# A change to a kernel

A Trainium2 kernel in raw Bass. Each change is traced through the code before it is run; then its result is given, and at the end why.

## The inputs

From the reference program:

~~~python
kernel_name = 'mk_conv_seq_d2_conv_nchw192_914bc8'
~~~

The reference program's inputs, by name, type and shape:

~~~text
x: float32 [8, 192, 64, 64]
L0_conv_ln_w: float32 [192]
L0_conv_ln_b: float32 [192]
L0_conv_in_proj_w: float32 [384, 192]
L0_conv_conv_w: float32 [192, 1, 3, 3]
L0_conv_conv_b: float32 [192]
L0_conv_x_proj_w: float32 [4, 20, 192]
L0_conv_dt_proj_w: float32 [4, 192, 12]
L0_conv_dt_proj_b: float32 [4, 192]
L0_conv_A_log: float32 [4, 192, 4]
L0_conv_Ds: float32 [4, 192]
L0_conv_out_norm_w: float32 [192]
L0_conv_out_norm_b: float32 [192]
L0_conv_out_proj_w: float32 [192, 192]
L1_conv_g_w: float32 [96, 192]
L1_conv_g_b: float32 [96]
L1_conv_theta_w: float32 [96, 192]
L1_conv_theta_b: float32 [96]
L1_conv_phi_w: float32 [96, 192]
L1_conv_phi_b: float32 [96]
L1_conv_W_w: float32 [192, 96]
L1_conv_W_b: float32 [192]
~~~

## The kernel

This version passes the check below. Parts that the changes do not touch are left out, as marked.

~~~python
from contextlib import ExitStack
import numpy as np
import concourse.bass as bass
from concourse import mybir
F32 = mybir.dt.float32
F32R = mybir.dt.float32r
ALU = mybir.AluOpType
ACT = mybir.ActivationFunctionType
AX = mybir.AxisListType
B, C, HH, WW = 8, 192, 64, 64
L = HH * WW
P = 128
R = C - P
NS, RANK, K = 4, 12, 4
O = 96
T = 512
NCH = L // T
RPC = T // WW
NX = RANK + 2 * NS
NT = NS + NS // 2
NP = NT // 2
LO = 32
ORDER = (0, 2, 1, 3)
EV = 2 * NCH
STORE = (3, 5, 7, 9, 11, 13, 14, 15)
ONE = NX + 2 * NS
PW = WW + 2
G = K * NCH
MT = L // P
MP = MT // 2
NU = 4 * NCH
ALOG_MAX = 85.0
V_LNW, V_LNB, V_CB, V_DS, V_ONW, V_ONB, V_WB = 0, 2, 4, 6, 14, 16, 18
V_A, V_TAP, V_TB, V_PB, NV = 20, 44, 62, 63, 64
def build(nc, nb, x, vec, w_in, w_x, w_dt, sel, fold, ident, w_out, w_att, gb, w_w, out):
# ... lines 36 to 38 left out
    with ctx:
        def sb(name, shape, dt=F32, where=ctx):
            return where.enter_context(nc.sbuf_tensor(name, shape, dt))
        def sem(name):
            return ctx.enter_context(nc.semaphore(name))
        pad0 = sb("pad0", [P, PW * PW])
# ... lines 45 to 67 left out
        phh = sb("phh", [O + 1, L], F32R, where=kx)
        phl = sb("phl", [O + 1, L], F32R, where=kx)
# ... lines 70 to 85 left out
        avg = sb("avg", [P, P])
# ... lines 87 to 92 left out
        Y = [pad0, gate[:, 1]]
        def chunk(t, c, order, lo=0, hi=P):
            if order == 0:
                return t[lo:hi, bass.ds(c * T, T)].rearrange("p (a b) -> p a b", b=WW)
            return t[lo:hi, 0:L].rearrange("p (h w) -> p w h", w=WW)[:, bass.ds(c * RPC, RPC), :]
        def flat(ap):
            return ap.rearrange("p (a b) -> p a b", b=WW)
        vx = ExitStack()
        gth = sb("gth", [P, MT, O + 1], F32R, where=vx)
        gtl = sb("gtl", [P, MT, O + 1], F32R, where=vx)
        thf = sb("thf", [O, T], where=vx)
        thc = [[sb(f"thc{q}{i}", [O + 1, T], F32R, where=vx) for i in range(2)] for q in range(2)]
        mx = sb("mx", [P, 4, NU // 4], where=vx)
        xa = sb("xa", [P, 2, T], where=vx)
        xb = sb("xb", [P, 2, T], where=vx)
        fa = sb("fa", [P, 2, T], where=vx)
        lnx = ExitStack()
        da = sb("da", [P, T], where=lnx)
        db = sb("db", [R, T], where=lnx)
        sqa = sb("sqa", [P, T], where=lnx)
        sqb = sb("sqb", [P, T], where=lnx)
        lnv = sb("lnv", [P, T], where=lnx)
        rstd = sb("rstd", [P, T], where=lnx)
        na = sb("na", [P, T], where=lnx)
        nb_ = sb("nb", [P, T], where=lnx)
        oa = sb("oa", [P, T], where=lnx)
        ob = sb("ob", [P, T], where=lnx)
        yt = sb("yt", [P, 2, T], where=lnx)
        phf = sb("phf", [O, T], where=lnx)
        zs = sb("zs", [P, 2, T], where=lnx)
        cs = sb("cs", [P, 2, T], where=lnx)
        tapw = sb("tapw", [P, 6, P], where=lnx)
        lnx.close()
        vx.close()
        scx = ExitStack()
        xd = sb("xd", [P, T], where=scx)
        xhl = [sb(f"xhl{i}", [P, T], F32R, where=scx) for i in range(2)]
        za = sb("za", [P, 2, T], where=scx)
        ze = sb("ze", [P, 2, T], where=scx)
        dt = [sb(f"dt{i}", [P, 2, T], where=scx) for i in range(2)]
        du = sb("du", [P, 2, T], where=scx)
        bs = [sb(f"bs{i}", [P, NP, 2, T], where=scx) for i in range(2)]
        dbu = sb("dbu", [P, NP, 2, T], where=scx)
        h = sb("h", [P, NT, T], where=scx)
        hc = sb("hc", [P, NP, 2, T], where=scx)
        scx.close()
        ps = ctx.enter_context(nc.psum_tensor("ps", [P, 8, T], F32))
        rden = nc.dram_tensor("rden", [T], F32, kind="Internal").ap()
        ct = nc.dram_tensor("ct", [4 * NS, L], F32, kind="Internal").ap()
        rows = [nc.dram_tensor(f"rows{i}", [NS, T], F32, kind="Internal").ap() for i in range(2)]
        s_load = sem("s_load")
        stage_done = sem("stage_done")
        mark = sem("mark")
        stages = 2
        def barrier(eng, b, n):
            eng.sem_inc(mark, 1)
            eng.drain().then_inc(stage_done, 1)
            eng.wait_ge(stage_done, b * (5 * stages) + (5 * (n + 1) + 5))
            eng.sem_inc(mark, 1)
        S = {n: sem(n) for n in (
            "pads_set", "rows_zero", "row_one", "xb_zero", "bias_row", "consts_set", "dsum_set", "borders_set", "scan_set", "att_set", "thc_set", "mx_link",
            "x_loaded0", "x_loaded1", "x_free", "mean_ready", "dev_ready", "sq_ready", "var_ready", "rstd_ready",
            "norm_ready", "z_ready", "xc_ready", "zs_ready", "gate_ready", "tap_ready",
# ... lines 156 to 165 left out
        LOADS = [(vecs[:, :], vec), (foldw[:, R:P], fold), (eye[:, :], ident), (wo0[:, R:C], w_out[0:P, 0:P]), (wo0[:, 0:R], w_out[0:P, P:C]),
# ... lines 167 to 186 left out
        NL = 16 * len(LOADS)
        def run_chunks(eng, b, body):
            def place(at):
                if not 0 <= at < G:
                    return None
                k, n = ORDER[at // NCH], at % NCH
                return k, n if k < 2 else NCH - 1 - n
            for at in range(G):
                body(at, at % 2, b * G + at, place(at - 1), place(at), place(at + 1), place(at + 2))
        def run_project(eng, step, early=None):
            step(0, 0, "np")
            step(1, 1, "np")
            step(2, 0, "npc")
            with eng.Fori(0, (NCH - 4) // 2) as cc:
                for e in range(2):
                    step(cc * 2 + (3 + e), (3 + e) % 2, "npcu")
            step(NCH - 1, 1, "pcu")
            for n, which in ((0, "cu"), (1, "cu"), (2, "u")):
                if early:
                    early(n)
                step(NCH + n, n % 2, which)
        def run_mix(eng, step):
            step(-1, 1, "n")
            step(0, 0, "np")
            with eng.Fori(0, (NCH - 4) // 2) as cc:
                for e in range(2):
                    step(cc * 2 + (1 + e), (1 + e) % 2, "np")
            step(NCH - 3, 1, "np")
            step(NCH - 2, 0, "np")
            step(NCH - 1, 1, "p")
        def run_attend(eng, attend):
            attend(0, 0, False, True)
            with eng.Fori(0, (NCH - 2) // 2) as cc:
                for e in range(2):
                    attend(cc * 2 + (1 + e), (1 + e) % 2, True, True)
            attend(NCH - 1, 1, True, False)
        TOPS = [0] + [2] * 4 + [3] * 8 + [0] * 3
        FIRST_TOP = [sum(TOPS[:m]) for m in range(MP)]
        assert sum(TOPS) == NU
        LAG = 2
        DEN_AT, RB_AT, WY_AT, WR_AT = 5, 8, 10, 12
        @block.sync
        def _(sp):
# ... lines 230 to 234 left out
            def load(im, i, c, q):
                sp.wait_ge(S["x_free"], i + 1)
                sl = bass.ds(c * T, T)
                sp.dma_start(xa[:, q, :], xr[im, 0:P, sl]).then_inc(S[f"x_loaded{q}"], 16)
                sp.dma_start(xb[0:R, q, :], xr[im, P:C, sl]).then_inc(S[f"x_loaded{q}"], 16)
            for q in range(2):
                load(0, q, q, q)
            with sp.Fori(0, nb) as b:
# ... lines 243 to 249 left out
                def body(at, par, g, before, now, nxt, after):
# ... lines 251 to 254 left out
                    else:
# ... lines 256 to 258 left out
                        src = xsf[m:m + NS, bass.ds(c * T, T)]
                    sp.wait_ge(S["dbu_ready"], g * NP + 1)
                    sp.dma_start(rows[par], src).then_inc(S["rows_saved"], 16)
                    sp.wait_ge(S["rows_saved"], g * 16 + 32)
                    whole = rows[par].rearrange("n t -> (n t)").unsqueeze(0).to_broadcast([P, NS * T])
                    sp.dma_start(bs[par][:, 0:2, :, :].rearrange("p q e t -> p (q e t)"), whole).then_inc(S[f"b_loaded{par}"], 16)
                    for half in range(2):
                        part = rows[par].rearrange("(e w) t -> w e t", w=2)[half:half + 1].to_broadcast([R, 2, T])
                        sp.dma_start(bs[par][half * R:half * R + R, 2, :, :], part).then_inc(S[f"b_loaded{par}"], 16)
                    if at in STORE:
                        sp.wait_ge(S["xlo_ready"], b * EV + (at + 2))
# ... lines 270 to 272 left out
                    if at >= EV:
                        if at == EV:
                            sp.wait_ge(S["c_stored0"], b * 32 + 32)
                            sp.wait_ge(S["c_stored1"], b * (32 * 7) + 32 * 7)
                        sp.wait_ge(S["cbc_ready"], g * NP + 1)
                        for m, row in ((0, RANK + NS), (2 * NS, R + RANK + NS)):
                            m += NS * (k // 2)
                            src = ct[m:m + NS, :].rearrange("r (h w) -> r h w", w=WW)[:, :, c * RPC:(c + 1) * RPC]
                            dst = xhl[par][row:row + NS, :].bitcast(F32).rearrange("p (h w) -> p h w", w=RPC)
                            sp.dma_start(dst, src).then_inc(S[f"c_loaded{par}"], 16)
                run_chunks(sp, b, body)
                barrier(sp, b, 0)
                with sp.Fori(0, NCH // 2) as cc:
                    for q in range(2):
                        load(b, (b * 2 + 1) * NCH + cc * 2 + q, cc * 2 + q, q)
                barrier(sp, b, 1)
                for q in range(2):
                    load((b + 1) % nb, (b * 2 + 2) * NCH + q, q, q)
                def store(c):
                    sp.wait_ge(S["fin_ready"], (b * NCH + c) * 2 + 4)
                    sl = bass.ds(c * T, T)
                    sp.dma_start(outr[b, 0:P, sl], fa[:, 0, :]).then_inc(S["out_stored"], 16)
                    sp.dma_start(outr[b, P:C, sl], fa[0:R, 1, :]).then_inc(S["out_stored"], 16)
                def attend(c, par, before, nxt):
                    i = b * NCH + c
# ... lines 298 to 312 left out
                store(NCH - 1)
            sp.wait_ge(S["out_stored"], nb * (32 * NCH) + 32)
            for q in range(2):
                sp.wait_ge(S[f"x_loaded{q}"], nb * (32 * NCH) + 32)
        @block.tensor
        def _(pe):
# ... lines 319 to 322 left out
            barrier(pe, 0, -1)
            def mean_of(bank, a, r, s):
                mm(ps[:, bank, :], avg[:, :], a, start=True, stop=False)
                mm(ps[:, bank, :], avg[:, :], r, start=False, stop=True).then_inc(S[s], 1)
            def first_mean(q, im):
                pe.wait_ge(S[f"x_loaded{q}"], im * (32 * NCH) + 32)
                pe.wait_ge(S["xb_zero"], im + 1)
                mean_of(0, xa[:, q, :], xb[:, q, :], "mean_ready")
            def first_var(im):
                pe.wait_ge(S["sq_ready"], im * (4 * NCH) + 2)
                mean_of(1, sqa[:, :], sqb[:, :], "var_ready")
            pe.wait_ge(S["rows_zero"], 2)
            pe.wait_ge(S["row_one"], 1)
            first_mean(0, 0)
            first_var(0)
            first_mean(1, 0)
            with pe.Fori(0, nb) as b:
                def two(bank, part):
                    w0 = slice(part * P, part * P + P)
                    mm(ps[:, bank, :], win0[:, w0], na[:, :], start=True, stop=False)
                    return mm(ps[:, bank, :], win1[:, w0], nb_[:, :], start=False, stop=True)
                def remainder(c):
                    if isinstance(c, int) and c == 0:
                        pe.wait_ge(S["tapw_ready"], b * 19 + 19)
                        pe.sem_inc(mark, 1)
                    pe.wait_ge(S["rem_free"], (b * NCH + c) + 1)
                    for j in range(6):
                        src = padi[1][:, bass.ds(c * RPC + j // 2, RPC), 2 * (j % 2):2 * (j % 2) + WW]
                        m = mm(flat(ps[:, 5, :]), tapw[:, j, :], src, start=(j == 0), stop=(j == 5))
                    m.then_inc(S["rem_ready"], 1)
# ... lines 353 to 373 left out
                def xdbl(k, c, e):
                    pe.wait_ge(S["xlo_ready"], e + 1)
                    w = slice((k // 2) * P, (k // 2) * P + P)
                    mm(ps[:, 0, :], wx0[:, w], u[:, 0, c * T:(c + 1) * T], start=True, stop=False)
                    mm(ps[:, 0, :], wx1[:, w], u[:, 1, c * T:(c + 1) * T], start=False, stop=True)\
                        .then_inc(S["xdbl_ready"], 1)
                def dtproj(k, c, at, g):
                    if at < EV:
                        pe.wait_ge(S["xd_ready"], b * EV + (at + 1))
                    elif at == EV:
                        pe.wait_ge(S["xs_ready"], b * NCH + NCH)
                    pe.wait_ge(S["dt_ready"], g + 1)
                    hi = P if at < EV else R
                    src = xd[:, :] if at < EV else xsf[0:R, c * T:(c + 1) * T]
                    for r in range(2):
                        m = mm(ps[:, 6 + r, :], wdt[0:hi, (2 * k + r) * P:(2 * k + r + 1) * P], src, start=True, stop=True)
                    m.then_inc(S["dtpre_ready"], 1)
                def spread(q, k, c, at, g):
                    pe.wait_ge(S["hc_ready"], g * NP + (q + 3))
                    if q == 0 and at < EV:
                        pe.wait_ge(S["xlo_ready"], b * EV + (at + 2))
                    if q == 0 and at >= EV:
                        pe.wait_ge(S[f"c_loaded{at % 2}"], b * (32 * NCH) + 32 * ((at - EV) // 2 + 1))
                    for e in range(2):
                        j = 2 * q + e
                        src = flat(xhl[at % 2][:, :]) if at < EV else xhl[at % 2][:, :].rearrange("p (h w) -> p w h", w=RPC)
                        m = mm(flat(ps[:, 4 + e, :]), selr[:, j * P:(j + 1) * P], src, start=True, stop=True)
                    m.then_inc(S["cbc_ready"], 1)
                def sum_first(k, c, g):
                    pe.wait_ge(S["y1_added"], g + 1)
                    pe.sem_inc(mark, 1)
                    y = chunk((u[:, 0] if k == 0 else pad0), c, k % 2)
                    mm(flat(ps[:, 1, :]), (skip0 if k == 0 else eye)[:, :], y, start=True, stop=False)
                    pe.wait_ge(S["hc_ready"], g * NP + 4)
                    for e in range(2):
                        m = mm(ps[:, 1, :], eye[:, :], hc[:, 0, e, :], start=False, stop=False)
                    m.then_inc(S["summed"], 1)
                def old_col(c, g):
                    pe.wait_ge(S["y1_added" if g is None else "y0_added"], b * G + (EV + 1) if g is None else g + 1)
                    mm(flat(ps[:, 1, :]), eye[:, :], chunk(pad0, c, 1), start=True, stop=False)
                def add_col(g):
                    pe.wait_ge(S["hc_ready"], g * NP + 4)
                    for e in range(2):
                        m = mm(ps[:, 1, :], eye[:, :], hc[:, 0, e, :], start=False, stop=False)
                    m.then_inc(S["summed"], 1)
                def old_rest_col(c, g):
                    pe.wait_ge(S["y1_added"], g + 1)
                    mm(ps[:, 0, :], eye1[R:P, :], ycol[R:P, c * T:(c + 1) * T], start=True, stop=False)
                def rest_col(k, g):
                    if k == 1:
                        pe.wait_ge(S["y1_added"], g + 1)
                    pe.wait_ge(S["hc_ready"], g * NP + 6)
                    for e in range(2):
                        m = mm(ps[:, 0, :], foldw[:, :], hc[:, 2, e, :], start=(k == 1 and e == 0), stop=(e == 1))
                    m.then_inc(S["summed"], 1)
                def sum_second(g):
                    pe.wait_ge(S["hc_ready"], g * NP + 5)
                    for e in range(2):
                        m = mm(ps[:, 1, :], eye[:, :], hc[:, 1, e, :], start=False, stop=(e == 1))
                    m.then_inc(S["summed"], 1)
                def sum_rest(k, c, g):
                    pe.wait_ge(S["y0_added"], g + 2)
                    y = chunk((u[:, 1] if k == 0 else gate[:, 1]), c, k % 2)
                    mm(flat(ps[:, 1, :]), (skip1 if k == 0 else eye1)[:, :], y, start=True, stop=False)
                    pe.wait_ge(S["hc_ready"], g * NP + 6)
                    for e in range(2):
                        m = mm(ps[:, 1, :], foldw[:, :], hc[:, 2, e, :], start=False, stop=(e == 1))
                    m.then_inc(S["summed"], 1)
# ... lines 442 to 472 left out
                def early(n):
                    if n == 0:
                        pe.wait_ge(S["u_ready"], b * NCH + 2)
                        pe.sem_inc(mark, 1)
                        xdbl(0, 0, b * EV)
                        dtproj(0, 0, 0, g_0)
                    elif n == 1:
                        pe.wait_ge(S["u_ready"], b * NCH + 3)
                        pe.sem_inc(mark, 1)
                        xdbl(0, 1, b * EV + 1)
# ... lines 483 to 492 left out
                def theta_of(xa_, xb_):
                    mm(ps[0:O, 7, :], wa0[:, 0:O], xa_, start=True, stop=False)
                    mm(ps[0:O, 7, :], wa1[0:R, 0:O], xb_, start=False, stop=True).then_inc(S["theta_ready"], 1)
                def top(j, i, par, t, m, bank):
                    if j == 0:
                        pe.wait_ge(S["thh_ready"], i + 1)
                    pe.wait_ge(S["top_read"], i * NU + (j + 1))
                    mm(ps[:, bank, :], thc[par][0][0:O, t * P:(t + 1) * P], phh[0:O, bass.ds(m * T, T)],
                       start=True, stop=True).then_inc(S["top_ready"], 1)
                def early_top(c, t):
                    m = c - 1
                    if t == 0:
                        pe.wait_ge(S["phh_ready"], i_0 + c)
                        pe.wait_ge(S["thh_ready"], i_0 + 1)
                    pe.wait_ge(S["top_read"], i_0 * NU + m * 4 + (t + 1))
                    mm(ps[:, 6 + t % 2, :], thc[0][0][0:O, t * P:(t + 1) * P], phh[0:O, bass.ds(m * T, T)],
                       start=True, stop=True).then_inc(S["top_ready"], 1)
                def step(c, par, which):
                    i, j = b * NCH + c, b * NCH + (c + 1)
                    n = (b * 2 + 1) * NCH + (c + 1)
                    q = 1 - par
                    if "n" in which:
                        pe.wait_ge(S["yt_ready"], j + 1)
                        mean_of(0, pad0[:, bass.ds((c + 1) * T, T)], yt[:, q, :], "mean_ready")
                    if "p" in which:
                        pe.wait_ge(S["gated_ready"], i * 2 + 4)
                        for bank, lo, hi in ((2, R, C), (3, 0, P)):
                            mm(ps[:, bank, :], wo0[:, lo:hi], oa[:, :], start=True, stop=False)
                            m = mm(ps[:, bank, :], wo1[:, lo:hi], ob[:, :], start=False, stop=True)
                        m.then_inc(S["mixed"], 1)
                    if "n" in which:
                        pe.wait_ge(S["sq_ready"], n * 2 + 2)
                        mean_of(1, sqa[:, :], sqb[:, :], "var_ready")
# ... lines 526 to 537 left out
                        pe.wait_ge(S["gtl_ready"], i + 1)
                        for t in range(T // P):
                            dst = ps[:, 5, t * P:t * P + O]
                            mm(dst, na[:, t * P:(t + 1) * P], wa0[:, 2 * O:3 * O], start=True, stop=False)
                            m = mm(dst, nb_[:, t * P:(t + 1) * P], wa1[:, 2 * O:3 * O], start=False, stop=True)
                        m.then_inc(S["gt_ready"], 1)
                    if early:
                        early_top(c, 2)
                        early_top(c, 3)
                pe.wait_ge(S["rows_zero"], b * 4 + 6)
                pe.wait_ge(S["row_one"], b + 2)
                run_mix(pe, step)
                barrier(pe, b, 1)
                def theta(c, i, before):
                    if before:
                        pe.wait_ge(S["fin_ready"], i * 2 - 2)
                    theta_of(pad0[:, bass.ds(c * T, T)], pad1[0:R, bass.ds(c * T, T)])
                def shift(i):
                    pe.wait_ge(S["nmx_ready"], i + 1)
                    for t in range(4):
                        q = mm(ps[O:O + 1, 7, t * P:(t + 1) * P], nmx[:, t:t + 1], eye[:, :], start=True, stop=True)
                    q.then_inc(S["shift_ready"], 1)
                def scores(mp, c, i, par, first):
# ... lines 561 to 563 left out
                    elif mp == 0:
                        pe.wait_ge(S["thl_ready"], i + 1)
                        pe.wait_ge(S["shift_loaded"], b * (64 * (NCH - 1)) + (c * 64 + 64))
                    pe.wait_ge(S["pf_ready"], s + 1)
# ... lines 568 to 575 left out
                def weigh(mp, i):
                    s = i * MP + mp
                    pe.wait_ge(S["pl_ready"], s + 3)
                    if mp == 0:
                        pe.wait_ge(S["yraw_ready"], i + 1)
                    for e in range(2):
                        m = 2 * mp + e
                        dst = ps[0:O + 1, 4, :]
                        mm(dst, gth[:, m, :], ph[:, mp % 2, e, :], start=(m == 0), stop=False)
                        mm(dst, gtl[:, m, :], ph[:, mp % 2, e, :], start=False, stop=False)
                        q = mm(dst, gth[:, m, :], pl[:, mp % 2, e, :], start=False, stop=(m == MT - 1))
                    q.then_inc(S["pv_ready"], 1)
                def turn_den(i):
                    pe.wait_ge(S["yraw_ready"], i + 2)
                    for t in range(4):
                        q = mm(ps[:, 7, t:t + 1], yraw[O:O + 1, t * P:(t + 1) * P], eye[O:O + 1, O:O + 1],
                               start=True, stop=True)
                    q.then_inc(S["den_ready"], 1)
                def spread_den(i):
                    pe.wait_ge(S["rden_ready"], i + 1)
                    for t in range(4):
                        q = mm(ps[0:O, 7, t * P:(t + 1) * P], rbt[:, t, :], eye[:, :], start=True, stop=True)
                    q.then_inc(S["rb_ready"], 1)
                def output(i, part, bank=7):
                    if part == 0:
                        pe.wait_ge(S["yn_ready"], i + 2)
                    elif bank == 7:
                        pe.wait_ge(S["fin_ready"], i * 2 + 3)
                    lo, hi = ((0, P), (P, C))[part]
                    mm(ps[0:hi - lo, bank, :], ww[:, lo:hi], yn[:, :], start=True, stop=True).then_inc(S["wy_ready"], 1)
# ... lines 606 to 620 left out
                            top(j, i + 1, 1 - par, j // (NU // 4), j % (NU // 4), 5 + j % 2)
                        if before:
                            if mp == WY_AT:
                                if nxt:
                                    pe.wait_ge(S["thf_ready"], i + 2)
                                output(i - 1, 0)
                            if mp == WR_AT:
                                output(i - 1, 1)
                for t in range(4):
                    top(NU - 4 + t, i_0, 0, t, NCH - 1, 5 + t % 2)
                shift(i_0)
                run_attend(pe, attend)
                last = i_0 + (NCH - 1)
                pe.wait_ge(S["pf_ready"], last * MP + (MP + 1))
                first_mean(0, b + 1)
                for mp in range(MP - LAG, MP):
                    weigh(mp, last)
                turn_den(last)
                first_var(b + 1)
# ... lines 640 to 644 left out
        def _(act):
            A = act.activation
# ... lines 647 to 654 left out
            def squares(n):
                act.wait_ge(S["dev_ready"], n * 2 + 2)
                A(sqa[:, :], da[:, :], ACT.Square).then_inc(S["sq_ready"], 1)
                A(sqb[0:R, :], db[:, :], ACT.Square).then_inc(S["sq_ready"], 1)
            def deviation(n):
                act.wait_ge(S["var_ready"], n + 1)
                A(lnv[:, :], ps[:, 1, :], ACT.Ln, bias=eps[:, :]).then_inc(S["rstd_ready"], 1)
                act.wait_ge(S["rstd_ready"], n * 2 + 1)
                A(rstd[:, :], lnv[:, :], ACT.Exp, scale=-0.5).then_inc(S["rstd_ready"], 1)
            squares(0)
            deviation(0)
            with act.Fori(0, nb) as b:
                def sigmoid(dst, src, name, at):
                    A(dst, src, ACT.Exp, scale=-1.0).then_inc(S[name], 1)
                    act.wait_ge(S[name], at + 1)
                    A(dst, dst, ACT.Ln, bias=1.0).then_inc(S[name], 1)
                    act.wait_ge(S[name], at + 2)
                    A(dst, dst, ACT.Exp, scale=-1.0).then_inc(S[name], 1)
# ... lines 673 to 703 left out
                def copy_xd(at, g):
                    act.wait_ge(S["xdbl_ready"], b * EV + (at + 1))
                    act.wait_ge(S["dtpre_ready"], g + 1)
                    act.wait_ge(S["rows_saved"], g * 16 + 16)
                    A(xd[0:NX, :], ps[0:NX, 0, :], ACT.Copy).then_inc(S["xd_ready"], 1)
                def store_xs(c):
                    A(chunk(xsf, c, 1, 0, R), flat(ps[0:R, 0, :]), ACT.Identity, bias=eye[0:R, ONE:ONE + 1]).then_inc(S["xs_ready"], 1)
                def copy_high(at, g):
                    act.wait_ge(S["cbc_ready"], g * NP + 1)
                    if at - 2 in STORE:
                        act.wait_ge(S["c_stored1"], b * (32 * 7) + 32 * (STORE.index(at - 2) + 1))
                    A(xhl[at % 2][:, :], ps[:, 0, :], ACT.Copy).then_inc(S["xhi_ready"], 1)
                def soft_abs(g):
                    act.wait_ge(S["dtpre_ready"], g + 2)
                    A(za[:, :, :], ps[:, 6:8, :], ACT.Abs).then_inc(S["soft_ready"], 1)
                def soft_relu(g):
                    A(ze[:, :, :], ps[:, 6:8, :], ACT.Relu).then_inc(S["soft_ready"], 1)
                def soft_exp(g):
                    act.wait_ge(S["soft_ready"], g * 5 + 1)
                    A(za[:, :, :], za[:, :, :], ACT.Exp, scale=-1.0).then_inc(S["soft_ready"], 1)
                def soft_one(g):
                    act.wait_ge(S["soft_ready"], g * 5 + 3)
                    A(ps[:, 6:8, :], za[:, :, :], ACT.Identity, bias=1.0).then_inc(S["soft_ready"], 1)
                def soft_log(par, g):
                    act.wait_ge(S["du_ready"], g * 2)
                    A(dt[par][:, :, :], za[:, :, :], ACT.Ln, bias=1.0).then_inc(S["soft_ready"], 1)
                def decay(k, q, e, s, par, g):
                    if q == 0 and e == 0:
                        act.wait_ge(S["dt_ready"], g + 2)
                    j = 2 * q + e
                    act.wait_ge(S["scan_link"], s * 2 + (e + 5))
                    A(ps[:, 2 + e, :], dt[par][:, 0 if j < NS else 1, :], ACT.Exp,
                      scale=negA[:, k * NT + j:k * NT + j + 1]).then_inc(S["dA_ready"], 1)
                def add_y0(k, c, g):
                    act.wait_ge(S["summed"], g * NP + 5)
                    A(chunk(pad0, c, k % 2), flat(ps[:, 1, :]), ACT.Copy).then_inc(S["y0_added"], 1)
                def add_y1(k, c, g):
                    act.wait_ge(S["summed"], g * NP + 6)
                    if k % 2:
                        A(ycol[R:P, c * T:(c + 1) * T], ps[R:P, 0, :], ACT.Copy).then_inc(S["y1_added"], 1)
                    else:
                        A(chunk(gate[:, 1], c, 0, R, P), flat(ps[R:P, 1, :]), ACT.Copy).then_inc(S["y1_added"], 1)
# ... lines 746 to 803 left out
                def split_theta(i, par):
                    act.wait_ge(S["theta_ready"], i + 1)
                    A(thf[:, :], ps[0:O, 7, :], ACT.Identity, bias=vecs[0:O, V_TB:V_TB + 1])\
                        .then_inc(S["thf_ready"], 1)
                    act.wait_ge(S["thf_ready"], i + 1)
                    A(thc[par][0][0:O, :], thf[:, :], ACT.Copy).then_inc(S["thh_ready"], 1)
                def step(c, par, which):
                    i, j = b * NCH + c, b * NCH + (c + 1)
# ... lines 812 to 815 left out
                    if "p" in which:
# ... lines 817 to 822 left out
                        act.wait_ge(S["phf_ready"], i + 1)
                        A(phh[0:O, bass.ds(c * T, T)], phf[:, :], ACT.Copy).then_inc(S["phh_ready"], 1)
                        act.wait_ge(S["gt_ready"], i + 1)
                        A(gth[:, bass.ds(c * 4, 4), 0:O], ps[:, 5, :].rearrange("p (t n) -> p t n", n=P)[:, :, 0:O],
                          ACT.Copy).then_inc(S["gth_ready"], 1)
                        act.wait_ge(S["phl_ready"], i + 2)
                        if isinstance(c, int) and c == 0:
                            split_theta(i, 0)
                run_mix(act, step)
                barrier(act, b, 1)
                def take_shift(i, par):
                    act.wait_ge(S["thl_ready"], i + 1)
                    act.wait_ge(S["shift_ready"], b + 1)
                    A(thc[par][0][O:O + 1, :], ps[O:O + 1, 7, :], ACT.Copy).then_inc(S["thc_ready"], 1)
                def read_sum(i):
                    act.wait_ge(S["pv_ready"], i * MP + (MP + 2))
                    act.wait_ge(S["yn_ready"], i + 1)
                    A(yraw[:, :], ps[0:O + 1, 4, :], ACT.Copy).then_inc(S["yraw_ready"], 1)
                i_0 = b * NCH
                def attend(c, par, before, nxt):
                    i = i_0 + c
                    for mp in range(MP):
# ... lines 845 to 855 left out
                        A(ph[:, mp % 2, :, :], pf[:, mp % 2, :, :], ACT.Copy).then_inc(S["ph_ready"], 1)
                act.wait_ge(S["thc_set"], b * 2 + 2)
                take_shift(i_0, 0)
                run_attend(act, attend)
# ... lines 860 to 863 left out
        def _(pool):
# ... lines 865 to 870 left out
            barrier(pool, 0, -1)
            def zero_rows(n, one, tiles):
                for t in tiles:
                    pool.memset(t, 0.0).then_inc(S["rows_zero"], 1)
                pool.wait_ge(S["rows_zero"], n)
                pool.sem_inc(mark, 1)
                pool.memset(nb_[R:R + 1, :], 1.0).then_inc(S["row_one"], 1)
                pool.wait_ge(S["row_one"], one)
                pool.sem_inc(mark, 1)
            zero_rows(2, 1, (sqb[R:P, :], nb_[R:P, :]))
            with pool.Fori(0, nb) as b:
# ... lines 882 to 898 left out
                def residue(par, g):
                    pool.wait_ge(S["soft_ready"], g * 5 + 5)
                    pool.tensor_tensor(dt[par][:, :, :], dt[par][:, :, :], ze[:, :, :], ALU.add).then_inc(S["sp_ready"], 1)
                def times_u(k, c, par, g):
                    pool.wait_ge(S["dt_ready"], g + 2)
                    pool.wait_ge(S["dbu_ready"], g * NP + 4)
                    for r in range(2):
                        m = pool.tensor_tensor(flat(du[:, r, :]), flat(dt[par][:, r, :]), chunk(u[:, r], c, k % 2), ALU.mult)
                        m.then_inc(S["du_ready"], 1)
                    pool.wait_ge(S["du_ready"], g * 2 + 4)
                def drive(q, s, par, g):
                    if q == 0:
                        pool.wait_ge(S[f"b_loaded{par}"], (g - par) * 24 + 48)
                    pool.wait_ge(S["scan_link"], s * 2 + 2)
                    r = 0 if 2 * q < NS else 1
                    pool.tensor_tensor(dbu[:, q, :, :], bs[par][:, q, :, :],
                                       du[:, r:r + 1, :].to_broadcast([P, 2, T]), ALU.mult).then_inc(S["dbu_ready"], 1)
                def body(at, par, g, before, now, nxt, after):
                    if nxt:
                        times_u(*nxt, 1 - par, g + 1)
                        for q in range(NP):
                            if q == NP - 1 and after:
                                residue(par, g + 2)
                            drive(q, (g + 1) * NP + q, 1 - par, g + 1)
# ... lines 923 to 925 left out
                times_u(0, 0, 0, g_0)
                pool.wait_ge(S["xc_ready"], b * NCH + NCH)
                pool.sem_inc(mark, 1)
                drive(0, g_0 * NP, 0, g_0)
                drive(1, g_0 * NP + 1, 0, g_0)
                residue(1, g_0 + 1)
                drive(2, g_0 * NP + 2, 0, g_0)
                pool.wait_ge(S["u_ready"], b * NCH + (NCH + 1))
                run_chunks(pool, b, body)
                barrier(pool, b, 0)
                zero_rows(b * 4 + 6, b + 2, (yt[R:P, :, :], sqb[R:P, :], nb_[R:P, :], ob[R:P, :]))
                pool.memset(xb[R:P, :, :], 0.0).then_inc(S["xb_zero"], 1)
                pool.wait_ge(S["xb_zero"], b + 2)
                pool.sem_inc(mark, 1)
                for n, (t, v) in enumerate(((phh[O:O + 1, :], 1.0), (phl[O:O + 1, :], 0.0), (gth[:, :, O:O + 1], 1.0),
                                            (gtl[:, :, O:O + 1], 0.0))):
                    pool.memset(t.bitcast(F32), v).then_inc(S["att_set"], 1)
                    pool.wait_ge(S["att_set"], b * 4 + (n + 1))
                    pool.sem_inc(mark, 1)
                barrier(pool, b, 1)
        @block.vector
        def _(dve):
            TT, TS, STT = dve.tensor_tensor, dve.tensor_scalar, dve.scalar_tensor_tensor
            dve.wait_ge(s_load, NL)
            TS(negA[:, :], vecs[:, V_A:V_A + K * NT], ALOG_MAX, None, ALU.min).then_inc(S["consts_set"], 1)
            for r in range(2):
                dve.tensor_reduce(dsum[:, r:r + 1], vecs[:, V_DS + 4 * r:V_DS + 4 * r + 4], AX.X, ALU.add)\
                    .then_inc(S["dsum_set"], 1)
            dve.wait_ge(S["dsum_set"], 2)
# ... lines 955 to 969 left out
            def link(ins, name, n):
                ins.then_inc(S[name], 1)
                dve.wait_ge(S[name], n)
            def deviate(n, srca, srcb):
                dve.wait_ge(S["mean_ready"], n + 1)
                TT(da[:, :], srca, ps[:, 0, :], ALU.subtract).then_inc(S["dev_ready"], 1)
                TT(db[:, :], srcb, ps[0:R, 0, :], ALU.subtract).then_inc(S["dev_ready"], 1)
            def first_deviate(im):
                dve.wait_ge(S["norm_ready"], im * (2 * NCH) + 2)
                deviate(im * (2 * NCH), xa[:, 0, :], xb[0:R, 0, :])
                dve.wait_ge(S["dev_ready"], im * (4 * NCH) + 2)
                dve.sem_inc(S["x_free"], 1)
            def first_norm(im):
                dve.wait_ge(S["rstd_ready"], im * (4 * NCH) + 2)
                TT(na[:, :], da[:, :], rstd[:, :], ALU.mult).then_inc(S["norm_ready"], 1)
                TT(nb_[0:R, :], db[:, :], rstd[0:R, :], ALU.mult).then_inc(S["norm_ready"], 1)
            first_deviate(0)
            first_norm(0)
            with dve.Fori(0, nb) as b:
                def convolve(c):
                    w = b * NCH + c
                    acc = chunk(u[:, 0], c, 0)
                    for n in range(8):
                        t = n if n < 4 else n + 1
                        dy, dx = t // 3, t % 3
                        src = padi[0][:, bass.ds(c * RPC + dy, RPC), dx:dx + WW]
                        if n > 0:
                            dve.wait_ge(S["conv_link"], w * 7 + n)
                        STT(acc, src, vecs[:, V_TAP + t:V_TAP + t + 1], acc, ALU.mult, ALU.add)\
                            .then_inc(S["conv_link" if n < 7 else "conv_ready"], 1)
                def step(c, par, which):
# ... lines 1001 to 1015 left out
                    if "n" in which:
# ... lines 1017 to 1019 left out
                        TT(na[:, :], da[:, :], rstd[:, :], ALU.mult).then_inc(S["norm_ready"], 1)
                        TT(nb_[0:R, :], db[:, :], rstd[0:R, :], ALU.mult).then_inc(S["norm_ready"], 1)
                    if "p" in which:
                        dve.wait_ge(S["zs_ready"], i * 3 + 3)
# ... lines 1024 to 1026 left out
                    if "u" in which:
# ... lines 1028 to 1030 left out
                        TT(u[:, :, sl], u[:, :, sl], cs[:, :, :], ALU.mult).then_inc(S["u_ready"], 1)
                dve.memset(xd[:, :], 1.0).then_inc(S["zero_h"], 1)
                dve.wait_ge(S["zero_h"], b * (K + 1) + 1)
                dve.sem_inc(S["scan_set"], 1)
                def low_half(at):
                    dve.wait_ge(S["xhi_ready"], b * EV + (at + 1))
                    TT(xhl[at % 2][R:P, :], ps[R:P, 0, :], xhl[at % 2][R:P, :].bitcast(F32), ALU.subtract).then_inc(S["xlo_ready"], 1)
                def residue(g):
                    dve.wait_ge(S["soft_ready"], g * 5 + 4)
                    STT(ps[:, 6:8, :], ps[:, 6:8, :], -1.0, za[:, :, :], ALU.add, ALU.subtract).then_inc(S["res_ready"], 1)
                def softplus(par, g):
                    dve.wait_ge(S["res_ready"], g + 1)
                    dve.wait_ge(S["sp_ready"], g + 1)
                    STT(dt[par][:, :, :], ps[:, 6:8, :], -1.0, dt[par][:, :, :], ALU.mult, ALU.add).then_inc(S["dt_ready"], 1)
                def scans(k, q, s):
                    step = -1 if k >= 2 else 1
                    end = T - 1 if step == 1 else 0
                    dve.wait_ge(S["dbu_ready"], s + 5)
                    for e in range(2):
                        j = 2 * q + e
                        dve.wait_ge(S["dA_ready"], s * 2 + (e + 1))
                        dve.tensor_tensor_scan(h[:, j, ::step], ps[:, 2 + e, ::step], dbu[:, q, e, ::step],
                                               h[:, j, end:end + 1], ALU.mult, ALU.add)\
                            .then_inc(S["scan_link"], 1)
                def times_c(q, s):
                    dve.wait_ge(S["scan_link"], s * 2 + 8)
                    dve.wait_ge(S["cbc_ready"], s + 5)
                    dve.wait_ge(S["summed"], s + 1)
                    TT(hc[:, q, :, :], h[:, 2 * q:2 * q + 2, :], ps[:, 4:6, :], ALU.mult).then_inc(S["hc_ready"], 1)
                def body(at, par, g, before, now, nxt, after):
# ... lines 1061 to 1072 left out
                    if nxt and nxt[0] != now[0]:
                        end = T - 1 if nxt[0] < 2 else 0
                        dve.wait_ge(S["hc_ready"], g * NP + (NP + 3))
                        dve.sem_inc(mark, 1)
                        dve.memset(h[:, :, end:end + 1], 0.0).then_inc(S["zero_h"], 1)
# ... lines 1078 to 1080 left out
                def early(n):
                    if n == 1:
                        low_half(0)
                    elif n == 2:
                        residue(g_0)
                        softplus(0, g_0)
                        low_half(1)
# ... lines 1088 to 1098 left out
                def add_rem(c, q):
                    TT(flat(yt[0:R, q, :]), flat(gate[R:P, 1, bass.ds(c * T, T)]), chunk(ycol, c, 1, R, P), ALU.add)\
                        .then_inc(S["yt_ready"], 1)
                def low_theta(i, par):
                    dve.wait_ge(S["thh_ready"], i + 1)
                    TT(thc[par][1][0:O, :], thf[:, :], thc[par][0][0:O, :].bitcast(F32), ALU.subtract)\
                        .then_inc(S["thl_ready"], 1)
                def early_top(m, t, col, bank):
                    dve.wait_ge(S["top_ready"], i_0 * NU + m * 4 + (t + 1))
                    dve.tensor_reduce(mx[:, t, col:col + 1], ps[:, bank, :], AX.X, ALU.max).then_inc(S["top_read"], 1)
                def step(c, par, which):
# ... lines 1110 to 1116 left out
                    if "p" in which:
# ... lines 1118 to 1120 left out
                        TT(na[:, :], ps[:, 2, :], xa[:, par, :], ALU.add).then_inc(S["x1_ready"], 1)
                        TT(nb_[0:R, :], ps[0:R, 3, :], xb[0:R, par, :], ALU.add).then_inc(S["x1_ready"], 1)
                        dve.wait_ge(S["x1_ready"], i * 2 + 2)
                        dve.sem_inc(S["x_free"], 1)
# ... lines 1125 to 1141 left out
                    if "p" in which:
# ... lines 1143 to 1148 left out
                        TT(gtl[:, gs, 0:O], ps[:, 5, :].rearrange("p (t n) -> p t n", n=P)[:, :, 0:O],
                           gth[:, gs, 0:O].bitcast(F32), ALU.subtract).then_inc(S["gtl_ready"], 1)
                        if early:
                            early_top(c - 1, 2, 1 + par, 6)
                            early_top(c - 1, 3, 1 + par, 7)
                            dve.wait_ge(S["top_read"], i_0 * NU + c * 4 + 2)
                            dve.wait_ge(S["mx_link"], i_0 + c)
                            TT(mx[:, :, 0:1], mx[:, :, 0:1], mx[:, :, 1 + par:2 + par], ALU.max)\
                                .then_inc(S["mx_link"], 1)
                        else:
                            low_theta(i, 0)
                add_rem(0, 0)
                run_mix(dve, step)
                barrier(dve, b, 1)
                def top(j, i):
                    dve.wait_ge(S["top_ready"], i * NU + (j + 1))
                    t, m = j // (NU // 4), j % (NU // 4)
                    dve.tensor_reduce(mx[:, t, m:m + 1], ps[:, 5 + j % 2, :], AX.X, ALU.max)\
                        .then_inc(S["top_read"], 1)
                def negate(i, c, first=False):
                    dve.wait_ge(S["top_read"], i * NU + NU + 2)
                    if first:
                        dve.wait_ge(S["mx_link"], i + NCH)
                        dve.tensor_reduce(nmx[:, :], mx[:, :, 0:4], AX.X, ALU.max, negate=True)\
                            .then_inc(S["nmx_ready"], 1)
                    else:
                        dve.wait_ge(S["shift_loaded"], b * (64 * (NCH - 1)) + c * 64)
                        dve.tensor_reduce(nmr[:, :], mx[:, :, :], AX.X, ALU.max, negate=True)\
                            .then_inc(S["nmx_ready"], 1)
                def low_exp(mp, s):
                    dve.wait_ge(S["ph_ready"], s + 1)
                    TT(pl[:, mp % 2, :, :], pf[:, mp % 2, :, :], ph[:, mp % 2, :, :].bitcast(F32), ALU.subtract)\
                        .then_inc(S["pl_ready"], 1)
                def invert(c):
                    dve.wait_ge(S["den_loaded"], b * (16 * (NCH - 1)) + (c * 16 + 16))
                    dve.reciprocal(rcol[:, :], dcol[:, :]).then_inc(S["rden_ready"], 1)
                def divide(c):
                    dve.wait_ge(S["rb_loaded"], b * (16 * (NCH - 1)) + (c * 16 + 16))
                    TT(yn[:, :], yraw[0:O, :], rdb[:, :], ALU.mult).then_inc(S["yn_ready"], 1)
                def invert_last(i):
                    dve.wait_ge(S["den_ready"], b + 1)
                    dve.reciprocal(rcol[:, :], ps[:, 7, 0:4]).then_inc(S["inv_link"], 1)
                    dve.wait_ge(S["inv_link"], b + 1)
                    for t in range(4):
                        m = TS(rbt[:, t, :], avg[:, 0:O], 0.0, rcol[:, t:t + 1], ALU.mult, ALU.add)
                    m.then_inc(S["rden_ready"], 1)
                def divide_last(i):
                    dve.wait_ge(S["rb_ready"], b + 1)
                    TT(yn[:, :], yraw[0:O, :], ps[0:O, 7, :], ALU.mult).then_inc(S["yn_ready"], 1)
                def finish(c, i, part, bank=7):
                    dve.wait_ge(S["wy_ready"], i * 2 + (part + 1))
                    if part == 0:
                        dve.wait_ge(S["out_stored"], i * 32 + 32)
                    hi = (P, R)[part]
                    STT(fa[0:hi, part, :], ps[0:hi, bank, :], vecs[0:hi, V_WB + part:V_WB + part + 1],
                        (pad0, pad1)[part][0:hi, bass.ds(c * T, T)], ALU.add, ALU.add).then_inc(S["fin_ready"], 1)
                i_0 = b * NCH
                def attend(c, par, before, nxt):
# ... lines 1207 to 1216 left out
                        if before:
                            if mp == DEN_AT:
                                invert(c - 1)
                            if mp == RB_AT:
                                divide(c - 1)
                            if mp == WY_AT:
                                finish(c - 1, i - 1, 0)
                            if mp == WR_AT:
                                finish(c - 1, i - 1, 1)
                for q in range(2):
                    dve.memset(thc[q][1][O:O + 1, :].bitcast(F32), 0.0).then_inc(S["thc_set"], 1)
                for t in range(4):
                    early_top(NCH - 1, t, 3, 5 + t % 2)
                negate(i_0, 0, True)
                run_attend(dve, attend)
                last = i_0 + (NCH - 1)
                first_deviate(b + 1)
                invert_last(last)
                divide_last(last)
                first_norm(b + 1)
                finish(NCH - 1, last, 0)
                finish(NCH - 1, last, 1, 6)
def kernel(x, L0_conv_ln_w, L0_conv_ln_b, L0_conv_in_proj_w, L0_conv_conv_w, L0_conv_conv_b, L0_conv_x_proj_w,
# ... lines 1240 to 1245 left out
    def put(col, v, twice=False):
        v = f(v)
        vec[:, col] = v[:P]
        vec[:, col + 1] = rem2(v)
# ... lines 1250 to 1252 left out
    ds, al, cw = f(L0_conv_Ds), f(L0_conv_A_log), f(L0_conv_conv_w).reshape(C, 9)
# ... lines 1254 to 1269 left out
        both = np.concatenate([dp[k].T, np.zeros((2 * NS, C), np.float32), db[k][None]], 0)
# ... lines 1271 to 1288 left out
    aps = [nc.dram_tensor(n, a.shape, F32, kind="ExternalInput").ap() for n, a in arrays.items()]
    res = nc.dram_tensor("out", [_nb, C, HH, WW], F32, kind="ExternalOutput").ap()
# ... lines 1291 to 1295 left out
~~~

## The check

Each version is built for the chip and then run in the instruction-level simulator with its race detector on. The run must end, and the outputs must be finite and agree with the reference within bounds. A version can fail by a data race, a semaphore race, a deadlock, NaN or inf, wrong values, a read of memory that it has not written, or a refusal by the build. The simulator fills memory that was never written with NaN and refuses most reads of bytes that still belong to an earlier tile.

## Change 1, to the kernel above

~~~diff
--- before.py
+++ after.py
@@ -100,6 +100,10 @@
         vx = ExitStack()
         gth = sb("gth", [P, MT, O + 1], F32R, where=vx)
         gtl = sb("gtl", [P, MT, O + 1], F32R, where=vx)
+        yt = sb("yt", [P, 2, T], where=vx)
+        sqb = sb("sqb", [P, T], where=vx)
+        nb_ = sb("nb", [P, T], where=vx)
+        ob = sb("ob", [P, T], where=vx)
         thf = sb("thf", [O, T], where=vx)
         thc = [[sb(f"thc{q}{i}", [O + 1, T], F32R, where=vx) for i in range(2)] for q in range(2)]
         mx = sb("mx", [P, 4, NU // 4], where=vx)
@@ -110,14 +114,10 @@
         da = sb("da", [P, T], where=lnx)
         db = sb("db", [R, T], where=lnx)
         sqa = sb("sqa", [P, T], where=lnx)
-        sqb = sb("sqb", [P, T], where=lnx)
         lnv = sb("lnv", [P, T], where=lnx)
         rstd = sb("rstd", [P, T], where=lnx)
         na = sb("na", [P, T], where=lnx)
-        nb_ = sb("nb", [P, T], where=lnx)
         oa = sb("oa", [P, T], where=lnx)
-        ob = sb("ob", [P, T], where=lnx)
-        yt = sb("yt", [P, 2, T], where=lnx)
         phf = sb("phf", [O, T], where=lnx)
         zs = sb("zs", [P, 2, T], where=lnx)
         cs = sb("cs", [P, 2, T], where=lnx)
@@ -125,13 +125,14 @@
         lnx.close()
         vx.close()
         scx = ExitStack()
-        xd = sb("xd", [P, T], where=scx)
         xhl = [sb(f"xhl{i}", [P, T], F32R, where=scx) for i in range(2)]
         za = sb("za", [P, 2, T], where=scx)
         ze = sb("ze", [P, 2, T], where=scx)
         dt = [sb(f"dt{i}", [P, 2, T], where=scx) for i in range(2)]
         du = sb("du", [P, 2, T], where=scx)
-        bs = [sb(f"bs{i}", [P, NP, 2, T], where=scx) for i in range(2)]
+        bs = [sb("bs0", [P, NP, 2, T], where=scx)]
+        xd = sb("xd", [P, T], where=scx)
+        bs.append(sb("bs1", [P, NP, 2, T], where=scx))
         dbu = sb("dbu", [P, NP, 2, T], where=scx)
         h = sb("h", [P, NT, T], where=scx)
         hc = sb("hc", [P, NP, 2, T], where=scx)
@@ -143,7 +144,7 @@
         s_load = sem("s_load")
         stage_done = sem("stage_done")
         mark = sem("mark")
-        stages = 2
+        stages = 1
         def barrier(eng, b, n):
             eng.sem_inc(mark, 1)
             eng.drain().then_inc(stage_done, 1)
@@ -285,7 +286,6 @@
                 with sp.Fori(0, NCH // 2) as cc:
                     for q in range(2):
                         load(b, (b * 2 + 1) * NCH + cc * 2 + q, cc * 2 + q, q)
-                barrier(sp, b, 1)
                 for q in range(2):
                     load((b + 1) % nb, (b * 2 + 2) * NCH + q, q, q)
                 def store(c):
@@ -512,8 +512,12 @@
                     n = (b * 2 + 1) * NCH + (c + 1)
                     q = 1 - par
                     if "n" in which:
+                        mm(ps[:, 0, :], avg[:, :], pad0[:, bass.ds((c + 1) * T, T)], start=True, stop=False)
                         pe.wait_ge(S["yt_ready"], j + 1)
-                        mean_of(0, pad0[:, bass.ds((c + 1) * T, T)], yt[:, q, :], "mean_ready")
+                        if isinstance(c, int) and c < 0:
+                            pe.wait_ge(S["rows_zero"], b * 4 + 6)
+                            pe.wait_ge(S["row_one"], b + 2)
+                        mm(ps[:, 0, :], avg[:, :], yt[:, q, :], start=False, stop=True).then_inc(S["mean_ready"], 1)
                     if "p" in which:
                         pe.wait_ge(S["gated_ready"], i * 2 + 4)
                         for bank, lo, hi in ((2, R, C), (3, 0, P)):
@@ -544,10 +548,7 @@
                     if early:
                         early_top(c, 2)
                         early_top(c, 3)
-                pe.wait_ge(S["rows_zero"], b * 4 + 6)
-                pe.wait_ge(S["row_one"], b + 2)
                 run_mix(pe, step)
-                barrier(pe, b, 1)
                 def theta(c, i, before):
                     if before:
                         pe.wait_ge(S["fin_ready"], i * 2 - 2)
@@ -627,7 +628,10 @@
                             if mp == WR_AT:
                                 output(i - 1, 1)
                 for t in range(4):
-                    top(NU - 4 + t, i_0, 0, t, NCH - 1, 5 + t % 2)
+                    early_top(NCH, t)
+                pe.wait_ge(S["att_set"], b * 4 + 4)
+                pe.wait_ge(S["thc_set"], b * 2 + 2)
+                pe.wait_ge(S["thl_ready"], i_0 + 1)
                 shift(i_0)
                 run_attend(pe, attend)
                 last = i_0 + (NCH - 1)
@@ -829,7 +833,6 @@
                         if isinstance(c, int) and c == 0:
                             split_theta(i, 0)
                 run_mix(act, step)
-                barrier(act, b, 1)
                 def take_shift(i, par):
                     act.wait_ge(S["thl_ready"], i + 1)
                     act.wait_ge(S["shift_ready"], b + 1)
@@ -932,17 +935,21 @@
                 drive(2, g_0 * NP + 2, 0, g_0)
                 pool.wait_ge(S["u_ready"], b * NCH + (NCH + 1))
                 run_chunks(pool, b, body)
+                pool.wait_ge(S["dbu_ready"], (b + 1) * (G * NP) + 4)
+                pool.sem_inc(mark, 1)
+                zero_rows(b * 4 + 6, b + 2, (yt[R:P, :, :], sqb[R:P, :], nb_[R:P, :], ob[R:P, :]))
+                def set_row(n, t, v):
+                    pool.memset(t.bitcast(F32), v).then_inc(S["att_set"], 1)
+                    pool.wait_ge(S["att_set"], b * 4 + (n + 1))
+                    pool.sem_inc(mark, 1)
+                set_row(0, phh[O:O + 1, :], 1.0)
+                set_row(1, phl[O:O + 1, :], 0.0)
                 barrier(pool, b, 0)
-                zero_rows(b * 4 + 6, b + 2, (yt[R:P, :, :], sqb[R:P, :], nb_[R:P, :], ob[R:P, :]))
                 pool.memset(xb[R:P, :, :], 0.0).then_inc(S["xb_zero"], 1)
                 pool.wait_ge(S["xb_zero"], b + 2)
                 pool.sem_inc(mark, 1)
-                for n, (t, v) in enumerate(((phh[O:O + 1, :], 1.0), (phl[O:O + 1, :], 0.0), (gth[:, :, O:O + 1], 1.0),
-                                            (gtl[:, :, O:O + 1], 0.0))):
-                    pool.memset(t.bitcast(F32), v).then_inc(S["att_set"], 1)
-                    pool.wait_ge(S["att_set"], b * 4 + (n + 1))
-                    pool.sem_inc(mark, 1)
-                barrier(pool, b, 1)
+                set_row(2, gth[:, :, O:O + 1], 1.0)
+                set_row(3, gtl[:, :, O:O + 1], 0.0)
         @block.vector
         def _(dve):
             TT, TS, STT = dve.tensor_tensor, dve.tensor_scalar, dve.scalar_tensor_tensor
@@ -1158,8 +1165,9 @@
                         else:
                             low_theta(i, 0)
                 add_rem(0, 0)
+                for q in range(2):
+                    dve.memset(thc[q][1][O:O + 1, :].bitcast(F32), 0.0).then_inc(S["thc_set"], 1)
                 run_mix(dve, step)
-                barrier(dve, b, 1)
                 def top(j, i):
                     dve.wait_ge(S["top_ready"], i * NU + (j + 1))
                     t, m = j // (NU // 4), j % (NU // 4)
@@ -1223,10 +1231,8 @@
                                 finish(c - 1, i - 1, 0)
                             if mp == WR_AT:
                                 finish(c - 1, i - 1, 1)
-                for q in range(2):
-                    dve.memset(thc[q][1][O:O + 1, :].bitcast(F32), 0.0).then_inc(S["thc_set"], 1)
                 for t in range(4):
-                    early_top(NCH - 1, t, 3, 5 + t % 2)
+                    early_top(NCH - 1, t, 3, 6 + t % 2)
                 negate(i_0, 0, True)
                 run_attend(dve, attend)
                 last = i_0 + (NCH - 1)
~~~

### Trace

1. Hunks in order.
   - SBUF: `yt`, `sqb`, `nb_`, `ob` move from `lnx` to just after `gtl` in `vx`.
   - SBUF: `xd` moves from the head of `scx` to between `bs0` and `bs1`.
   - `stages` becomes 1, and `barrier(..., b, 1)` goes from sp, pe, act, pool and dve.
   - PE mix step: the mean on bank 0 is split in two, with the `pad0` half before `yt_ready`. The `rows_zero`/`row_one` waits move between the halves, for c < 0 only.
   - PE tail: `top` on banks 5/6 becomes `early_top(NCH, t)` on banks 6/7. Waits on `att_set`, `thc_set` and `thl_ready` are added before `shift`.
   - Pool: `zero_rows` and the `phh`/`phl` row memsets move ahead of barrier 0, behind a `dbu_ready` wait. The `gth`/`gtl` rows and `xb` stay after it.
   - DVE: the `thc` row memsets move before `run_mix`; the last tops read banks 6/7.

2. Layout, in bytes per partition from the common base of `vx` and `scx`. `gth` and `gtl` are 32*97*4 = 12416 each, ending at 24832. Then `yt` ends at 28928, `sqb` 30976, `nb_` 33024, `ob` 35072, `thf` 37120, the four `thc` 45312, `mx` 45440, `xa` 49536, `xb` 53632, `fa` 57728, `da` 59776, `db` 61824, `sqa` 63872, `lnv` 65920, `rstd` 67968, `na` 70016, `oa` 72064; from `phf` on nothing moves. In `scx`: `xhl` to 4096, `za` 8192, `ze` 12288, `dt` 20480, `du` 24576, `bs0` 36864, `xd` 38912, `bs1` 51200, `dbu` 63488, `h` 75776, `hc` 88064. The peak is unchanged.

3. Can Pool's early `zero_rows` hit live scan data? Its four tiles lie in 24832..35072, all inside `bs0` (24576..36864). The last chunk, at = 31, has par 1 and uses `bs1`; `bs0` is last loaded for at = 30. `drive` waits `b_loaded0` in full before reading it, so no DMA is still landing. `pool.wait_ge(S["dbu_ready"], (b + 1) * (G * NP) + 4)` must mean every drive: `times_u` at g = 0 passes at 4 and `scans` at s = 0 needs 5, so the base is 4 and the total for b = 0 is 4 + 96 = 100. It equals the wait. All `bs0` reads have completed.

4. Next image: can the `bs0` DMA destroy `nb_`/`sqb` while projection reads them? The load follows `xd` data (its exact wait is in left-out body lines), `copy_xd` waits `xdbl_ready`, and PE issues `xdbl` in `early(0)`, after `step(NCH - 1, ...)`. The Trainium skill's TensorE page says matmuls complete in program order, so every `two()` read is done. `yt` and `ob` are only used in mix.

5. `xd`'s `memset` at the start of an image now covers the tail of `thf` and most of `thc[0][0]`. DVE reaches it after `finish(NCH - 1, last, 1, 6)`, which waits on PE's last `wy_ready`; PE's theta reads precede that. In mix `thf` is written after barrier 0, after the last `dtproj` on `xd`. No overlap in time.

6. `na`, `rstd` and `lnv` now lie under `h`, and `fa` and most of `xb` under `dbu`. Where `h` is first cleared is left out; `zs` already lay under it, so it cannot precede projection. DVE's `low_half(1)` follows `xhi_ready`, hence PE's `xdbl`, hence the `na` reads. Pool's `drive(0)` needs `b_loaded0`, which has the same chain for `xb`. For `fa`, the open question is the last store of the previous image: the printed pool lines do not wait `out_stored`. The old `fa` (43392..47488) lay in `bs1`, which sp itself overwrites by DMA; any wait for it is in left-out sp or pool lines. A wait before sp's body would also order `b_loaded0`. This remains a residual risk, not a finding.

7. The early `phh`/`phl` row memsets at partition 96: what shares the `kx` bytes? Those lines are left out. Printed scan-end readers are `xsf[0:R]` on PE (not partition 96), sp's row reads of `xsf` (finished, since all `b_loaded` counts were waited), Pool's `u` reads (finished by `dbu_ready`), `pad0`, `gate` and `ycol`. The latter three are read in mix while `phh` is filled, so they cannot share it. Nothing printed contradicts the move.

8. Barrier counts: the initial n = -1 needs 5; b = 0 needs 10; b = 1 needs 15. Five engines each contribute one per barrier, so the formula matches `stages = 1`.

9. The split mean. At c = -1 the `pad0` chunk 0 and bank 0 are past barrier 0. At c = 0 chunk 1 goes to bank 0, whose old mean DVE read in `deviate`; PE waited `sq_ready` in the previous step, and `squares` needs both `dev_ready` increments. The later steps with `n` repeat this. No matmul sits between the two halves, so the accumulation flags hold. `yt` rows and the `nb_` one row: 2 + 4 gives `rows_zero` 6 for b = 0, and `row_one` 2. Both are reached before Pool's barrier.

10. Last tops: j = 28..31 on banks 6,7,6,7 continue the parity of j = 24..27. `top_read` has base 2, so waiting j + 1 means reads through j - 2 are complete. `phh_ready >= i_0 + 8` covers the last chunk. DVE reads bank `6 + t % 2`, matching PE. In attention, `top` j = 0 uses bank 5, last holding the `gt` product; DVE's `gtl` and the ACT `gth` copy it depends on precede `nmx_ready`, which `shift` waits on. j = 1 on bank 6 waits for every read of the previous 32.

11. `shift` writes partition 96 of bank 7. DVE's bank 7 reads are finished: `negate` waits `top_read >= i * NU + NU + 2`. ACT's read of theta precedes `thl_ready`. The `thc` rows lie at 39168 and above under `bs1`, and are memset after barrier 0; PE and ACT wait `thc_set >= b * 2 + 2`.

12. Waits lost with barrier 1: PE cannot pass `shift` until DVE has finished mix, and ACT's attention work hangs off PE's `shift_ready` and scores. Pool's rows are covered by `att_set >= b * 4 + 4`. Bank 1 was read by `deviation` before DVE's normalisation; banks 2 and 3 were read for `x1_ready`. Pool may enter the next image early: its printed drives wait on projection results, while lines 882-898 are left out. `tapw`, if built there, lies only under `hc`, which barrier 0 closes. Sp's next loads wait `x_free`.

13. No circular wait appears: Pool's early work needs only its own drives, and PE's new waits are on producers that run before PE is needed. The riskiest new access is `zero_rows` over `bs0` during the last chunk, closed by the `dbu_ready` wait. The remaining doubt lies in `fa` under `dbu` and in the left-out `kx` contents. The forecast is a pass.

Verdict before the run: it passes the check (chance of passing: 80 in 100).

### Result

The version passed the check.

## Why change 1 passed

A near version failed with a data race:

~~~text
RaceCondition: Serialization hazard (Pool instruction with Q7 core 4 writing SBUF partitions 64-79 then Pool instruction with Q7 core 0 writing SBUF partitions 64-79): the earlier instruction is Pool instruction #241 and engine Pool is only synchronized with Pool instructions through #238 when the current instruction issues; two Q7 cores both reading, or both writing, the same 16 SBUF partitions at the same time can corrupt data and hang the Pool engine (seen on trn2 hardware). Make the Pool engine wait for the earlier instruction's completion before it issues the current one.
Earlier instruction:
[cut]
~~~

From that version to this one:

~~~diff
--- before.py
+++ after.py
@@ -632,4 +632,5 @@
                 pe.wait_ge(S["att_set"], b * 4 + 4)
                 pe.wait_ge(S["thc_set"], b * 2 + 2)
+                pe.wait_ge(S["thl_ready"], i_0 + 1)
                 shift(i_0)
                 run_attend(pe, attend)
@@ -935,4 +936,6 @@
                 pool.wait_ge(S["u_ready"], b * NCH + (NCH + 1))
                 run_chunks(pool, b, body)
+                pool.wait_ge(S["dbu_ready"], (b + 1) * (G * NP) + 4)
+                pool.sem_inc(mark, 1)
                 zero_rows(b * 4 + 6, b + 2, (yt[R:P, :, :], sqb[R:P, :], nb_[R:P, :], ob[R:P, :]))
                 def set_row(n, t, v):
~~~

The place most likely to break is Pool's early `zero_rows`, now run straight after the scan instead of behind barrier 0. Its tiles `yt`, `sqb`, `nb_` and `ob` share bytes with `bs0`, and Pool's own last drives can still be in flight when `run_chunks` ends. `pool.wait_ge(S["dbu_ready"], (b + 1) * (G * NP) + 4)` holds Pool until all 96 drives of the image have completed: for b = 0 the value is 100, from a base of 4.

The near version lacked that wait and the `mark` increment after it. Its message names two Pool instructions, Q7 core 4 of the earlier and core 0 of the later, both writing partitions 64-79. That fits a full-width Pool operation, likely a last `drive`, whose core 4 serves 64-79, followed by a memset starting at partition `R` = 64, where cores are counted from the start partition. Before the change the drain inside `barrier(pool, b, 0)` stood between them. The rule is the message's; the GPSIMD page supports it by stating that consecutive Pool instructions are no barrier between cores.

The other differing line, `pe.wait_ge(S["thl_ready"], i_0 + 1)`, orders `shift` after `low_theta`. The message does not concern it, and its absence alone is not run.

On a chip. No chip run of this version is shown, and a pass in the simulator leaves that open.

The trace in hindsight. The forecast was right. Step 3 decided it: it counts `dbu_ready` to 100 and shows all drives complete before the memsets. It argued from the bytes of `bs0` and did not mention the hazard between Q7 cores, which the same wait closes.

Step 10 holds for bank 5: `shift` waits on `nmx_ready`, whose `negate` follows the last `gtl` write in DVE's queue. The new `thl_ready` wait would not cover that write, because its `low_theta` runs at the first chunk of mix.

Steps 4, 6, 7 and 12 rested partly on left-out lines. The pass settles for the checker the doubts over `fa` under `dbu` and the `kx` bytes.

To carry over. When Pool memsets starting at another partition are moved out from behind a drain to follow full-width Pool work, check for a wait on that work's completion count before the first memset, and recount its base and total.
